# A change to a kernel

A Trainium2 kernel in raw Bass. Each change is traced through the code before it is run; then its result is given, and at the end why.

## The inputs

The reference program's inputs, by name, type and shape:

~~~text
x: float32 [50000, 64]
src: int32 [50000]
dst: int32 [50000]
edge_type_16: int32 [50000]
L0_gnn_weight: float32 [16, 64, 64]
L1_gnn_weight: float32 [8, 64, 64]
L1_gnn_w_comp: float32 [16, 8]
L1_gnn_h_bias: float32 [64]
L1_gnn_loop_weight: float32 [64, 64]
~~~

## The kernel

This version passes the check below. Parts that the changes do not touch are left out, as marked.

~~~python
from contextlib import ExitStack
import numpy as np
import concourse.bass as bass
from concourse import mybir
P = 128
D = 64
T = 4
RING = 4
A, B = 4, 4
WIN = 4
WINDOWS = ((0, 2), (40, 3), (80, WIN))
CUTS = tuple(n // RING for n, _ in WINDOWS[1:])
SHOWS_FROM = (6, 20, 10, 20)
SHOW_CUTS = tuple(sorted({*SHOWS_FROM, *CUTS}))
NG = 8
EPS = 1e-5
ALU = mybir.AluOpType
ACT = mybir.ActivationFunctionType
AX = mybir.AxisListType
F32 = mybir.dt.float32
BF16 = mybir.dt.bfloat16
I32 = mybir.dt.int32
I16 = mybir.dt.int16
U8 = mybir.dt.uint8
def padded_tiles(n):
    return -(-n // (P * NG)) * NG
class Step:
    def __init__(self, turn, u, total, past=0, least=None):
        self.fixed = isinstance(turn, int)
        self.turn, self.u, self.total, self.past = turn + u // RING, u % RING, total, past
        self.least = (turn if self.fixed else least) + u // RING
    def back(self, lag):
        return Step(self.turn, self.u - lag, self.total, self.past, self.least)
    @property
    def live(self):
        return not self.fixed or 0 <= RING * self.turn + self.u < self.total
    @property
    def n(self):
        return self.turn * RING + self.u
    def had(self, n):
        return not self.fixed or RING * self.turn + self.u >= n
    def count(self, each=1, ago=0):
        return (self.turn * RING + self.past * self.total + (self.u + 1 - ago)) * each
    def uses(self, each, ago=0):
        per_pass = (self.total - self.u + RING - 1) // RING
        return (self.turn + self.past * per_pass + (1 - ago)) * each
def window(s):
    n = RING * s.least + s.u
    return next(w for first, w in reversed(WINDOWS) if n >= first)
def shows(s):
    return s.live and s.least >= SHOWS_FROM[s.u]
def shown_before(s):
    if not isinstance(s.turn, int):
        return sum((s.turn - f if s.least >= f else 0) + (u < s.u and s.least >= f) for u, f in enumerate(SHOWS_FROM))
    return sum(max(0, s.turn - f + (u < s.u)) for u, f in enumerate(SHOWS_FROM))
def pipeline(eng, total, lags, step, past=0, head=1, cuts=()):
    end = total // RING
    written = -(-lags // RING)
    for s in range(RING * head):
        step(Step(s // RING, s % RING, total, past))
    first = head
    for cut in (*cuts, end):
        if cut > first:
            with eng.Fori(first, cut) as turn:
                for u in range(RING):
                    step(Step(turn, u, total, past, first))
        if cut < end:
            for n in range(RING * cut, RING * (cut + written)):
                step(Step(n // RING, n % RING, total, past))
        first = cut + written
    for s in range(RING * end, total + lags):
        step(Step(s // RING, s % RING, total, past))
def two_layer_rgcn(nc, x, src_cols, dst_rows, dst_cols, type_rows, type_cols, W0, V1, comp1, bias1, loop1, out):
    N = x.shape[0]
    R = W0.shape[0]
    NB = V1.shape[0]
    NT = padded_tiles(N)
    NF = N // P
    NR = N - NF * P
    ET = dst_cols.shape[1]
    QUADS = ET // T
    GROUPS = NT // NG
    TPP = dst_rows.shape[1] // P
    EP = type_rows.shape[1]
    WC = WIN * D
    LAST = (NT - 1) * D
    assert R == A * B and A == 4 and ET % T == 0 and D * 2 == P
    assert QUADS * T == NT and NF // T == QUADS - 1 and NF % T and NR
    with ExitStack() as ctx:
        def sb(name, shape, dt=F32):
            return ctx.enter_context(nc.sbuf_tensor(name, shape, dt))
        def psum(name, shape):
            return ctx.enter_context(nc.psum_tensor(name, shape, F32))
        def sem(name):
            return ctx.enter_context(nc.semaphore(name))
        mask_dram = nc.dram_tensor("mask_dram", [A, ET * P], BF16).ap()
        span_dram = nc.dram_tensor("span_dram", [2, ET], I32).ap()
        x1_dram = nc.dram_tensor("x1_dram", [P, NT * D], F32).ap()
        h1_dram = nc.dram_tensor("h1_dram", [P * NT, D], F32).ap()
# ... lines 100 to 109 left out
        src_h = sb("src_h", [P, ET], I32)
        dst_i = sb("dst_i", [P, ET], I32)
        low_i = sb("low_i", [P, ET], I32)
        low_f = sb("low_f", [P, ET])
        rel0 = sb("rel0", [P, ET])
        rel = sb("rel", [P, ET])
        drow = sb("drow", [ET // TPP, TPP, P], I32)
        lohi = sb("lohi", [ET // TPP, 2, TPP], I32)
        span = sb("span", [P, 2, ET], I32)
        wide = sb("wide", [P, ET], I32)
        widest = sb("widest", [P, 1], I32)
        passes = sb("passes", [P, 1], I32)
        off0 = sb("off0", [1, QUADS, T], I32)
        off = sb("off", [1, QUADS, T], I32)
        type_r = sb("type_r", [P, EP], I32)
        type_a = sb("type_a", [P, EP], I32)
        mask_r = sb("mask_r", [P, A, EP], BF16)
        type_c = sb("type_c", [P, ET], I32)
        type_b = sb("type_b", [P, ET], I32)
        is_b = sb("is_b", [P, ET, B], U8)
        w0 = sb("w0", [P, 2, B, D])
        w1 = sb("w1", [P, 2 * B, D])
        wt = sb("wt", [P, 2 * B, D])
        v1 = sb("v1", [P, NB, D])
        comp = sb("comp", [P, 2 * B, NB])
        loopw = sb("loopw", [P, 2, D])
        bias = sb("bias", [1, 2, D])
        ones = sb("ones", [1, P])
        reach = sb("reach", [1, ET], I32)
        passes1 = sb("passes1", [P, 1], I32)
        idx = sb("idx", [P, RING, T], I32)
        mask = sb("mask", [P, RING, 2, T * P], BF16)
        sel = sb("sel", [P, RING, T, B], U8)
        rows = sb("rows", [P, RING, T, D])
        x_part = sb("x_part", [P, RING, T, D])
        first_pass = sb("first_pass", [P, 1])
        sums = sb("sums", [P, RING, NG])
        mean = sb("mean", [P, RING, NG])
        spread = sb("spread", [P, RING, NG])
        std = sb("std", [P, RING, NG])
        rstd = sb("rstd", [P, RING, NG])
        total = sb("total", [P, 2, T])
        squares = sb("squares", [P, 2, T])
        negm = sb("negm", [P, 2, T])
        shift = sb("shift", [P, 2, T])
        twice = sb("twice", [P, 2, T, 2, D])
        masked = sb("masked", [P, 2, 2, T * P])
        scratch = sb("scratch", [P, 2, T, D])
        msg = sb("msg", [P, 2, T, D])
        rest = sb("rest", [P, 2, T, D])
        low = sb("low", [P, 2, T, D], BF16)
        hot = sb("hot", [P, 2, T, WIN * P], BF16)
        dense = sb("dense", [P, RING, NG * D])
        shown = sb("shown", [P, RING, NG * D])
        square_of_x1 = rows[:].rearrange("p (i r) t d -> p i (r t d)", i=2)
        hT_sb = masked[:].rearrange("p i q e -> p (i q) e")
        last_x1 = [shown[:, r] for r in range(RING)]
        last_x1 += [x_part[:, 2 * r:2 * r + 2].rearrange("p i t d -> p (i t d)") for r in range(2)]
        last_x1 += [w0[:].rearrange("k p b o -> k (p b o)")]
        ps_t = [psum(f"ps_t{i}", [P, T * P]) for i in range(2)]
        ps_y = [psum(f"ps_y{i}", [P, T, B, D]) for i in range(2)]
        ps_w = [psum(f"ps_w{i}", [P, 2, WC]) for i in range(2)]
        w0_in = sem("w0_in")
        const_in = sem("const_in")
        edges_in = sem("edges_in")
        src_in = sem("src_in")
        acc_zero = sem("acc_zero")
        zero_made = sem("zero_made")
        made = sem("made")
        c_dve = sem("c_dve")
        span_out = sem("span_out")
        span_in = sem("span_in")
        mask_out = sem("mask_out")
        ready = sem("ready")
        class Layer:
            def __init__(s, n):
                s.idx_in = [sem(f"idx_in{n}{i}") for i in range(RING)]
                s.mask_in = [sem(f"mask_in{n}{i}") for i in range(RING)]
                s.sel_in = [sem(f"sel_in{n}{i}") for i in range(RING)]
                s.rows_in = [[sem(f"rows_in{n}{i}{h}") for h in range(2)] for i in range(RING)]
                s.total_done = sem(f"total_done{n}")
                s.negm_done = sem(f"negm_done{n}")
                s.squares_done = sem(f"squares_done{n}")
                s.std_done = sem(f"std_done{n}")
                s.rstd_done = sem(f"rstd_done{n}")
                s.shift_done = sem(f"shift_done{n}")
                s.twice_done = sem(f"twice_done{n}")
                s.turned = sem(f"turned{n}")
                s.masked_done = sem(f"masked_done{n}")
                s.prod_done = sem(f"prod_done{n}")
                s.first_done = sem(f"first_done{n}")
# ... lines 201 to 218 left out
        layers = [Layer(0), Layer(1)]
        held = {name: sem(f"held_{name}") for name in ("pool", "sp", "dve")}
        x1_done = sem("x1_done")
        m_sum = sem("m_sum")
# ... lines 223 to 243 left out
        MOVES = 2 * len(WINDOWS)
        edge_tiles_by_window = [(T * n, T * quads_by_window[i + 1], w) for i, (n, w) in enumerate(WINDOWS)]
        acc_tiles = acc[:].rearrange("p (t d) -> p t d", d=D)
        quads = [Step(n // RING, n % RING, QUADS) for n in range(QUADS)]
        SHOWN = sum(shows(q) for q in quads)
        shown_by_place = [sum(shows(q) for q in quads[u::RING]) for u in range(RING)]
        assert GROUPS - SHOWN == len(last_x1)
        lowest = [NG * shown_before(q) for q in quads]
        REACHES = len(set(lowest))
        HT_LAG, ACC_LAG = 4, 6
        SHOW_LOAD_LAG, SHOW_STORE_LAG = 6, 9
        LAST_STORES = len(last_x1) + 1
        X_LAG = 4
        HALF_ACC = NT // 2 * D
        def dense_tiles(s):
            return dense[:, s.u].rearrange("p (t d) -> p t d", d=D)
        def halves(s):
            return s.turn * (RING // 2) + (s.u // 2 + 1)
        def loops(s):
            return ps_y[s.u % 2][:, 0:2].rearrange("n t b o -> n (t b o)").rearrange("n (j m) -> n j m", m=2 * D)
        def load_passes(eng, kind, layer):
            count = passes1 if layer else passes
            return nc.values_load(count[0:1, 0:1], engines=[kind], min_val=1, max_val=-(-NT // WINDOWS[0][1]) + layer,
                                  skip_runtime_bounds_check_because="a span of node tiles over WIN")
        def high(words):
            return words.bitcast(BF16).rearrange("... (d two) -> ... d two", two=2)[..., 1]
        def place_uses(w):
            return w.turn - SHOWS_FROM[w.u] + w.past * shown_by_place[w.u]
        def group_dram(table, n):
            return table[bass.ds(n * (NG * P), NG * P), :].rearrange("(t p) d -> p t d", p=P)
        def pass_start(eng, L, k):
            eng.wait_ge(L.start, k + 1)
        block = ctx.enter_context(nc.Block())
        @block.sync
        def _(sp):
# ... lines 279 to 285 left out
            sp.wait_ge(span_out, 16)
            sp.dma_start(span[0:1], span_dram.unsqueeze(0)).then_inc(span_in, 16)
            sp.dma_start(low_i[:], span_dram[0].unsqueeze(0).broadcast_to([P, ET])).then_inc(span_in, 16)
            sp.wait_ge(c_dve, 9)
            sp.dma_start(mask_dram.rearrange("a (q e) -> q a e", e=EP), mask_r[:]).then_inc(mask_out, 16)
            sp.wait_ge(mask_out, 16)
            def x_load(L, s):
                if not s.fixed or s.n < NF // T:
                    sp.dma_start(x_part[:, s.u],
                                 x[bass.ds(s.n * (T * P), T * P), :].rearrange("(t p) d -> p t d", p=P)).then_inc(L.x_in[s.u], 16)
                else:
                    sp.dma_start(x_part[:, s.u, 0:NF % T],
                                 x[s.n * T * P:NF * P, :].rearrange("(t p) d -> p t d", p=P)).then_inc(L.x_in[s.u], 16)
                    sp.dma_start(x_part[0:NR, s.u, NF % T], x[NF * P:N, :]).then_inc(L.x_tail, 16)
            def last_loads(s):
                first = RING * SHOWS_FROM[0]
                if s.fixed and s.n == first:
                    for u in range(RING):
                        sp.wait_ge(m_x1_out[u], 16 * ((GROUPS - u + RING - 1) // RING))
                        sp.wait_ge(m_h_out[u], 16 * ((GROUPS - u + RING - 1) // RING))
                    sp.wait_ge(m_acc, GROUPS)
                if s.fixed and first <= s.n < first + len(last_x1):
                    n = SHOWN + s.n - first
                    sp.dma_start(last_x1[s.n - first], x1_dram[:, n * NG * D:(n + 1) * NG * D]).then_inc(l_x1_in, 16)
            def show_loads(w):
                if shows(w):
                    if not w.fixed or w.turn > SHOWS_FROM[w.u]:
                        sp.wait_ge(f_out[w.u], place_uses(w) * 16)
                        sp.sem_inc(held["sp"], 1)
                    sp.dma_start(dense[:, w.u], x1_dram[:, bass.ds(shown_before(w) * (NG * D), NG * D)]
                                 ).then_inc(f_x1_in[w.u], 16)
            def show_stores(w):
                if shows(w):
                    sp.wait_ge(f_sum, shown_before(w) + (1 + w.past * SHOWN))
                    sp.sem_inc(held["sp"], 1)
                    tiles = dense[:, w.u].rearrange("p (t d) -> p t d", d=D)
                    sp.dma_start(group_dram(out, shown_before(w)), tiles).then_inc(f_out[w.u], 16)
            def edge_loads(L, layer, index):
                passes_r = load_passes(sp, mybir.EngineType.SP, layer)
                def step(s):
# ... lines 326 to 332 left out
                    if m.live:
# ... lines 334 to 336 left out
                        for p in range(2):
                            for a2 in range(2):
                                sp.dma_start(
                                    mask[a2 * D:a2 * D + D, m.u, p],
                                    mask_dram[2 * p + a2, bass.ds(m.n * (T * P), T * P)].unsqueeze(0)
                                    .broadcast_to([D, T * P])).then_inc(L.mask_in[m.u], 16)
                    if layer == 1:
                        last_loads(s)
# ... lines 345 to 358 left out
                with sp.Fori(0, passes_r) as k:
                    pass_start(sp, L, k)
                    pipeline(sp, QUADS, SHOW_STORE_LAG if layer else L.turn_lag + 1, step, k, head=L.head,
                             cuts=SHOW_CUTS if layer else ())
                    if layer == 1:
                        for u in range(RING):
# ... lines 365 to 371 left out
            def mid(s):
                b = s.back(3)
                if b.live:
                    if b.fixed and b.n == 0:
                        sp.wait_ge(x1_done, 1)
                    columns = bass.ds(b.n * (NG * D), NG * D)
                    if b.had(RING):
                        sp.wait_ge(m_acc, b.count(ago=RING))
                        sp.sem_inc(held["sp"], 1)
                    sp.dma_start(x1_dram[:, columns], acc[:, columns]).then_inc(m_x1_out[b.u], 16)
                    sp.wait_ge(m_h[b.u % 2], halves(b))
                    sp.sem_inc(held["sp"], 1)
                    sp.dma_start(h1_columns[:, columns], shown[:, b.u]).then_inc(m_h_out[b.u], 16)
            h1_columns = h1_dram.rearrange("(p t) d -> p (t d)", p=P)
            pipeline(sp, GROUPS, 3, mid, head=2)
            edge_loads(layers[1], 1, src_h)
            sp.wait_ge(l_out, 16 * LAST_STORES)
        @block.gpsimd
        def _(pool):
            nc.gpsimd.memset(loopw[:], 0.0).then_inc(made, 1)
            nc.gpsimd.memset(zero[:], 0.0).then_inc(zero_made, 1)
            nc.gpsimd.iota(iota_i[:], pattern=[[1, WIN * P]], base=0, channel_multiplier=0).then_inc(made, 1)
            nc.gpsimd.iota(row_i[:], pattern=[[0, 1]], base=0, channel_multiplier=1).then_inc(made, 1)
            nc.gpsimd.memset(eps[:], EPS).then_inc(made, 1)
            nc.gpsimd.memset(one[:], 1.0).then_inc(made, 1)
            nc.gpsimd.memset(first_pass[:], 1.0).then_inc(made, 1)
            nc.gpsimd.memset(ones[:], 1.0).then_inc(made, 1)
            nc.gpsimd.memset(acc[:, 0:HALF_ACC], 0.0).then_inc(acc_zero, 1)
            starts = [n for n in range(QUADS) if n == 0 or lowest[n] != lowest[n - 1]] + [QUADS]
            for n0, n1 in zip(starts, starts[1:]):
                nc.gpsimd.memset(reach[:, n0 * T:n1 * T], lowest[n0]).then_inc(reach_made, 1)
            def gathers(L, layer, table):
                passes_r = load_passes(pool, mybir.EngineType.Pool, layer)
                def gather(s):
                    if not s.live:
                        return
                    pool.wait_ge(L.idx_in[s.u], s.uses(16))
                    if s.had(RING):
                        pool.wait_ge(L.twice_done, s.count(ago=RING))
                    pool.sem_inc(held["pool"], 1)
                    for t in range(T):
                        nc.gpsimd.indirect_dma_start(
                            out=rows[:, s.u, t], out_offset=None, in_=table,
                            in_offset=bass.IndirectOffsetOnAxis(ap=idx[:, s.u, t:t + 1], axis=0),
                        ).then_inc(L.rows_in[s.u][t // 2], 16)
                with pool.Fori(0, passes_r) as k:
                    pass_start(pool, L, k)
                    pipeline(pool, QUADS, 0, gather, k, head=2)
            pool.wait_ge(ready, 1)
            gathers(layers[0], 0, x)
            def mid(n):
                if n < GROUPS:
                    if n >= RING:
                        pool.wait_ge(m_h[n % 2], (n - RING) // 2 + 1)
                    pool.wait_ge(m_mean, n + 1)
                    tiles = dense[:, n % RING].rearrange("p (t d) -> p t d", d=D)
                    nc.gpsimd.tensor_tensor(tiles, acc_tiles[:, n * NG:(n + 1) * NG],
                                            mean[:, n % RING].unsqueeze(2).broadcast_to([P, NG, D]),
                                            ALU.subtract).then_inc(m_cent, 1)
                h = n - 3
                if h >= 0 and h % 2:
                    r = h % RING
                    pool.wait_ge(m_rstd, h + 1)
                    if h >= RING:
                        pool.wait_ge(m_h_out[r], 16 * (h // RING))
                        pool.wait_ge(m_turned, h - RING + 1)
                    tiles = dense[:, r].rearrange("p (t d) -> p t d", d=D)
                    nc.gpsimd.tensor_tensor(shown[:, r].rearrange("p (t d) -> p t d", d=D), tiles,
                                            rstd[:, r].unsqueeze(2).broadcast_to([P, NG, D]),
                                            ALU.mult).then_inc(m_h[1], 1)
            for n in range(GROUPS + 3):
                mid(n)
            for u in range(RING):
                pool.wait_ge(m_h_out[u], 16 * ((GROUPS - u + RING - 1) // RING))
            gathers(layers[1], 1, h1_dram)
        @block.tensor
        def _(pe):
            def edge_products(L, weights, layer):
                passes_r = load_passes(pe, mybir.EngineType.PE, layer)
                def turn_rows(s):
                    pe.wait_ge(L.twice_done, s.count())
                    if s.had(2):
                        pe.wait_ge(L.masked_done, s.count(ago=2))
                    for t in range(T):
                        mm = pe.transpose(ps_t[s.u % 2][:, t * P:t * P + P],
                                          twice[:, s.u % 2, t].rearrange("e a d -> e (a d)"), ident[:])
                    mm.then_inc(L.turned, 1)
                def products(s):
                    pe.wait_ge(L.masked_done, s.count())
                    if s.had(2):
                        pe.wait_ge(L.chosen, s.count(each=B - 1, ago=2))
                    for t in range(T):
                        for p in range(2):
                            mm = pe.matmul(ps_y[s.u % 2][:, t].rearrange("e b o -> e (b o)"),
                                           masked[:, s.u % 2, p, t * P:t * P + P],
                                           weights(p), start=(p == 0), stop=(p == 1))
                    mm.then_inc(L.prod_done, 1)
                def windows(s):
                    pe.wait_ge(L.hot_done, s.count())
                    pe.wait_ge(L.low_done, s.count())
                    for h in range(2):
                        if s.had(1):
                            pe.wait_ge(L.added, s.count(each=T, ago=1) - (2 - 2 * h))
                        for j in range(2):
                            t = 2 * h + j
                            parts = high(msg[:, s.u % 2, t]), high(rest[:, s.u % 2, t]), low[:, s.u % 2, t]
                            for w in range(window(s)):
                                for n, part in enumerate(parts):
                                    mm = pe.matmul(ps_w[h][:, j, w * D:w * D + D],
                                                   hot[:, s.u % 2, t, w * P:w * P + P],
                                                   part, start=(n == 0), stop=(n == 2))
                        mm.then_inc(L.win_done, 1)
                def step(s):
                    turned, made_, won = s.back(L.turn_lag), s.back(L.prod_lag), s.back(L.win_lag)
                    if turned.live:
                        turn_rows(turned)
                    if made_.live:
                        products(made_)
                    if won.live:
                        windows(won)
                with pe.Fori(0, passes_r) as k:
                    pass_start(pe, L, k)
                    pipeline(pe, QUADS, L.win_lag, step, k, head=L.head, cuts=CUTS)
            pe.wait_ge(ready, 1)
            pe.wait_ge(w0_in, 16 * 4)
            edge_products(layers[0], lambda p: w0[:, p].rearrange("k b o -> k (b o)"), 0)
            pe.wait_ge(const_in, 16 * 9)
            def mid(s):
                t = s.back(3)
                if t.live:
                    pe.wait_ge(m_h[t.u % 2], halves(t))
                    if t.had(2):
                        pe.wait_ge(m_hT, t.count(ago=2))
                    for j in range(NG // 2):
                        mm = pe.transpose(ps_t[t.u % 2][:, j * P:j * P + P], shown[:, t.u, j * P:j * P + P], ident[:])
                    mm.then_inc(m_turned, 1)
                b = s.back(4)
                if b.live:
                    pe.wait_ge(m_hT, b.count())
                    if b.had(2):
                        pe.wait_ge(m_acc, b.count(ago=2))
                    for j in range(NG // 2):
                        pe.matmul(loops(b)[:, j], hT_sb[:, b.u, j * P:j * P + P],
                                  loopw[:].rearrange("k a o -> k (a o)"), start=True, stop=False)
                        mm = pe.matmul(loops(b)[:, j], ones[:], bias[:].rearrange("k a o -> k (a o)"),
                                       start=False, stop=True)
                    mm.then_inc(m_loop, 1)
            pipeline(pe, GROUPS, 4, mid, head=2)
            edge_products(layers[1], lambda p: w1[:, p * B:p * B + B].rearrange("k b o -> k (b o)"), 1)
        @block.scalar
        def _(act):
            w_split = W0.rearrange("(p a b) d o -> a d p b o", p=2, a=2)
            v_split = V1.rearrange("c d o -> d c o")
            comp_split = comp1.rearrange("(p a b) c -> a p b c", p=2, a=2)
            for a2 in range(2):
                for p in range(2):
                    act.dma_start(w0[a2 * D:a2 * D + D, p], w_split[a2, :, p]).then_inc(w0_in, 16)
            act.wait_ge(made, 7)
            for a2 in range(2):
                half_p = slice(a2 * D, a2 * D + D)
                for p in range(2):
                    act.dma_start(comp[half_p, p * B:p * B + B],
                                  comp_split[a2, p].unsqueeze(0).broadcast_to([D, B, NB])).then_inc(const_in, 16)
                act.dma_start(v1[half_p], v_split).then_inc(const_in, 16)
                act.dma_start(loopw[half_p, a2], loop1).then_inc(const_in, 16)
            act.dma_start(bias[:], bias1.unsqueeze(0).unsqueeze(0).broadcast_to([1, 2, D])).then_inc(const_in, 16)
            act.wait_ge(zero_made, 1)
            rest_acc = acc[:, HALF_ACC:]
            act.activation(rest_acc, zero[:, 0:1].broadcast_to([P, rest_acc.shape[1]]), ACT.Copy).then_inc(acc_zero, 1)
            act.wait_ge(ready, 1)
            def edge_scalars(L, layer):
                passes_r = load_passes(act, mybir.EngineType.Activation, layer)
                def total_rows(s):
                    for t in range(T):
                        if t % 2 == 0:
                            act.wait_ge(L.rows_in[s.u][t // 2], s.uses(8 * T))
                        a = act.activation(scratch[:, 0, t], rows[:, s.u, t], ACT.Copy,
                                           accum_out=total[:, s.u % 2, t:t + 1])
                    a.then_inc(L.total_done, 1)
                def negate(s):
                    act.wait_ge(L.total_done, s.count())
                    if s.had(2):
                        act.wait_ge(L.shift_done, s.count(ago=2))
                    act.activation(negm[:, s.u % 2], total[:, s.u % 2], ACT.Copy,
                                   scale=-1.0 / D).then_inc(L.negm_done, 1)
                def square(s):
                    act.wait_ge(L.negm_done, s.count())
                    for t in range(T):
                        a = act.activation(scratch[:, 1, t], rows[:, s.u, t], ACT.Square, bias=negm[:, s.u % 2, t:t + 1],
                                           accum_out=squares[:, s.u % 2, t:t + 1])
                    a.then_inc(L.squares_done, 1)
                def deviation(s):
                    act.wait_ge(L.squares_done, s.count())
                    if s.had(2):
                        act.wait_ge(L.rstd_done, s.count(ago=2))
                    act.activation(std[:, s.u % 2, 0:T], squares[:, s.u % 2], ACT.Sqrt,
                                   scale=1.0 / D, bias=eps[:]).then_inc(L.std_done, 1)
                def normalize(s):
                    act.wait_ge(L.shift_done, s.count())
                    if s.had(2):
                        act.wait_ge(L.turned, s.count(ago=2))
                    for t in range(T):
                        a = act.activation(twice[:, s.u % 2, t], rows[:, s.u, t].unsqueeze(1).broadcast_to([P, 2, D]), ACT.Relu,
                                           scale=rstd[:, s.u % 2, t:t + 1], bias=shift[:, s.u % 2, t:t + 1])
                    a.then_inc(L.twice_done, 1)
                def double(s):
                    for h in range(2):
                        act.wait_ge(L.rows_in[s.u][h], s.uses(8 * T))
                    if s.had(2):
                        act.wait_ge(L.turned, s.count(ago=2))
                    act.activation(twice[:, s.u % 2], rows[:, s.u].unsqueeze(2).broadcast_to([P, T, 2, D]),
                                   ACT.Relu).then_inc(L.twice_done, 1)
                def far(s):
                    if s.had(2):
                        act.wait_ge(L.win_done, s.count(each=2, ago=2))
                    nodes = window(s) * P
                    for t in range(T):
                        a = act.activation(hot[:, s.u % 2, t, 0:nodes], iota[:, 0:nodes], ACT.Abs,
                                           bias=rel[:, bass.ds(s.n * T + t, 1)])
                    a.then_inc(L.far_done, 1)
                def one_hot(s):
                    act.wait_ge(L.far_done, s.count())
                    tiles = hot[:, s.u % 2, :, 0:window(s) * P]
                    act.activation(tiles, tiles, ACT.Relu, scale=-1.0, bias=one[:]).then_inc(L.hot_done, 1)
                def first(s):
                    act.wait_ge(L.prod_done, s.count())
                    if s.had(2):
                        act.wait_ge(L.win_done, s.count(each=2, ago=2))
                    act.activation(msg[:, s.u % 2], ps_y[s.u % 2][:, :, 0], ACT.Copy).then_inc(L.first_done, 1)
# ... lines 601 to 622 left out
            def mid(s):
                q = s.back(1)
                if q.live:
                    act.wait_ge(m_cent, q.count())
                    if q.had(2):
                        act.wait_ge(m_spread, q.count(ago=2))
                    act.activation(square_of_x1[:, q.u % 2], dense[:, q.u], ACT.Square).then_inc(m_square, 1)
                c = s.back(HT_LAG)
                if c.live:
                    if c.had(RING):
                        act.wait_ge(m_loop, c.count(ago=RING))
                    act.wait_ge(m_turned, c.count())
                    act.activation(hT_sb[:, c.u], ps_t[c.u % 2][:], ACT.Relu).then_inc(m_hT, 1)
                e = s.back(ACC_LAG)
                if e.live:
                    act.wait_ge(m_loop, e.count())
                    act.wait_ge(m_x1_out[e.u], e.uses(16))
                    act.activation(acc[:, bass.ds(e.n * (NG * D), NG * D)],
                                   loops(e).rearrange("n j m -> n (j m)"), ACT.Copy).then_inc(m_acc, 1)
                b = s.back(2)
                if b.live:
                    act.wait_ge(m_spread, b.count())
                    if b.had(RING):
                        act.wait_ge(m_rstd, b.count(ago=RING))
                    act.activation(std[:, b.u], spread[:, b.u], ACT.Sqrt, scale=1.0 / D, bias=eps[:]).then_inc(m_std, 1)
            pipeline(act, GROUPS, ACC_LAG, mid, head=3)
            edge_scalars(layers[1], 1)
            for j, x1 in enumerate(last_x1):
                n = SHOWN + j
                tiles = x1.rearrange("p (t d) -> p t d", d=D)
                act.wait_ge(l_sum, j + 1)
                whole = min((n + 1) * NG, NF) - n * NG
                act.dma_start(out[n * NG * P:(n * NG + whole) * P, :].rearrange("(t p) d -> p t d", p=P),
                              tiles[:, 0:whole]).then_inc(l_out, 16)
                if whole < NG:
                    act.dma_start(out[NF * P:N, :], tiles[0:NR, whole]).then_inc(l_out, 16)
        @block.vector
        def _(dve):
            steps = [0]
            def done(ins):
                steps[0] += 1
                ins.then_inc(c_dve, 1)
                dve.wait_ge(c_dve, steps[0])
            dve.wait_ge(edges_in, 16 * 4)
            dve.wait_ge(src_in, 16)
            done(dve.tensor_reduce(lohi[:, 0], drow[:], AX.X, ALU.min))
            done(dve.tensor_scalar(lohi[:, 0], lohi[:, 0], P.bit_length() - 1, None, ALU.arith_shift_right))
            done(dve.tensor_reduce(lohi[:, 1], drow[:], AX.X, ALU.max))
            done(dve.tensor_scalar(lohi[:, 1], lohi[:, 1], P.bit_length() - 1, None, ALU.arith_shift_right))
            done(dve.tensor_scalar(type_a[:], type_r[:], B.bit_length() - 1, None, ALU.arith_shift_right))
            for a in range(A):
                done(dve.tensor_scalar(mask_r[:, a], type_a[:], float(a), None, ALU.is_equal))
            done(dve.tensor_scalar(type_b[:], type_c[:], B - 1, None, ALU.bitwise_and))
            for b in range(B):
                done(dve.tensor_scalar(is_b[:, :, b], type_b[:], float(b), None, ALU.is_equal))
            dve.wait_ge(made, 7)
            done(dve.tensor_copy(iota[:], iota_i[:]))
            done(dve.tensor_copy(row[:], row_i[:]))
            done(dve.tensor_scalar(ident[:], iota[:, 0:P], row[:, 0:1], None, ALU.is_equal))
            dve.wait_ge(span_in, 32)
            done(dve.tensor_tensor(wide[0:1], span[0:1, 1], span[0:1, 0], ALU.subtract))
            for e0, e1, w in edge_tiles_by_window:
                part = wide[0:1, e0:e1]
                by, bits = {2: (1, 1), 3: (171, 9), 4: (1, 2)}[w]
                assert all(by * n >> bits == n // w for n in range(NT))
                done(dve.tensor_scalar(part, part, by, None, ALU.mult))
                done(dve.tensor_scalar(part, part, bits, None, ALU.arith_shift_right))
            done(dve.tensor_reduce(widest[0:1], wide[0:1], AX.X, ALU.max))
            done(dve.tensor_scalar(passes[0:1], widest[0:1], 1, None, ALU.add))
            dve.nop().then_inc(layers[0].start, 1)
            dve.nop().then_inc(ready, 1)
            def edge_sums(L, layer):
                passes_r = load_passes(dve, mybir.EngineType.DVE, layer)
                def invert(s):
                    i = s.u % 2
                    dve.wait_ge(L.std_done, s.count())
                    if s.had(2):
                        dve.wait_ge(L.twice_done, s.count(ago=2))
                    dve.reciprocal(rstd[:, i, 0:T], std[:, i, 0:T]).then_inc(L.rstd_done, 1)
                def offset(s):
                    i = s.u % 2
                    dve.wait_ge(L.rstd_done, s.count())
                    dve.wait_ge(L.negm_done, s.count())
                    dve.tensor_tensor(shift[:, i], negm[:, i], rstd[:, i, 0:T], ALU.mult).then_inc(L.shift_done, 1)
                def mask_rows(s, p):
                    i = s.u % 2
                    if p == 0:
                        dve.wait_ge(L.turned, s.count())
                        dve.wait_ge(L.mask_in[s.u], s.uses(16 * 4))
                        if s.had(2):
                            dve.wait_ge(L.prod_done, s.count(ago=2))
                    m = dve.tensor_tensor(masked[:, i, p], ps_t[i][:], mask[:, s.u, p], ALU.mult)
                    if p:
                        m.then_inc(L.masked_done, 1)
                def choose(s, b):
                    i = s.u % 2
                    if b == 1:
                        dve.wait_ge(L.first_done, s.count())
                        dve.wait_ge(L.sel_in[s.u], s.uses(16))
                        dve.sem_inc(held["dve"], 1)
                    elif layer == 1:
                        dve.wait_ge(L.chosen, s.count(each=B - 1) - (B - b))
                        dve.sem_inc(held["dve"], 1)
                    dve.copy_predicated(msg[:, i], sel[:, s.u, :, b:b + 1].broadcast_to([P, T, D]),
                                        ps_y[i][:, :, b]).then_inc(L.chosen, 1)
                def split_rest(s):
                    i = s.u % 2
                    dve.wait_ge(L.chosen, s.count(each=B - 1))
                    dve.tensor_tensor(rest[:, i], msg[:, i], high(msg[:, i]), ALU.subtract).then_inc(L.rest_done, 1)
                def split_low(s):
                    i = s.u % 2
                    dve.wait_ge(L.rest_done, s.count())
                    dve.tensor_tensor(low[:, i], rest[:, i], high(rest[:, i]), ALU.subtract).then_inc(L.low_done, 1)
                def one_hot(s, t):
                    i = s.u % 2
                    if t == 0 and s.had(2):
                        dve.wait_ge(L.win_done, s.count(each=2, ago=2))
                    if t % 2:
                        dve.wait_ge(L.chosen, s.count(each=B - 1) - (1 - t // 2) - 1)
                    nodes = window(s) * P
                    h = dve.tensor_scalar(hot[:, i, t, 0:nodes], iota[:, 0:nodes], rel[:, bass.ds(s.n * T + t, 1)],
                                          None, ALU.is_equal)
                    if t == T - 1:
                        h.then_inc(L.hot_done, 1)
                def add_x(s):
                    dve.wait_ge(L.x_in[s.u], s.uses(16))
                    if s.fixed and s.n == NF // T:
                        dve.wait_ge(L.x_tail, (s.past + 1) * 16)
                    before = s.back(X_LAG)
                    if before.live:
                        dve.wait_ge(L.added, before.count(each=T))
                    if s.had(1):
                        dve.wait_ge(L.x_added, s.count(ago=1))
                    to = acc[:, bass.ds(s.n * (T * D), T * D)]
                    dve.scalar_tensor_tensor(to, x_part[:, s.u].rearrange("p t d -> p (t d)"), first_pass[:, 0:1],
                                             to, ALU.mult, ALU.add).then_inc(L.x_added, 1)
                def add_window(s, t, at):
                    if t % 2 == 0:
                        dve.wait_ge(L.win_done, s.count(each=2) - (1 - t // 2))
                    before = s.back(1 - X_LAG)
                    if layer == 0 and t == 0 and before.live:
                        dve.wait_ge(L.x_added, before.count())
                    if s.had(1) or t > 0:
                        dve.wait_ge(L.added, s.count(each=T) - (T - t))
                    columns = window(s) * D
                    to = acc[:, bass.ds(at, columns)]
                    dve.tensor_tensor(to, ps_w[t // 2][:, t % 2, 0:columns], to, ALU.add).then_inc(L.added, 1)
                def show(w):
                    dve.wait_ge(L.added, w.count(each=T))
                    dve.wait_ge(f_x1_in[w.u], (place_uses(w) + 1) * 16)
                    tiles = dense[:, w.u]
                    dve.scalar_tensor_tensor(tiles, acc[:, bass.ds(shown_before(w) * (NG * D), NG * D)], 0.0, tiles,
                                             ALU.max, ALU.add).then_inc(f_sum, 1)
                def step(s):
# ... lines 777 to 821 left out
                with dve.Fori(0, passes_r) as k:
                    for e0, e1, w in edge_tiles_by_window:
                        by = float(w * P) if layer else float(-w * P)
                        dve.tensor_scalar(rel[:, e0:e1], rel[:, e0:e1], by, None, ALU.add).then_inc(L.moved, 1)
                        part = off[:, e0 // T:e1 // T]
                        dve.tensor_scalar(part, part, w * D, LAST, ALU.add, ALU.min).then_inc(L.moved, 1)
                    dve.wait_ge(L.moved, (k + 1) * MOVES + (0 if layer else k))
                    pipeline(dve, QUADS, L.add_lag, step, k, head=L.head, cuts=SHOW_CUTS if layer else CUTS)
                    dve.wait_ge(L.added, (k + 1) * (QUADS * T))
                    if layer == 0:
                        dve.wait_ge(L.x_added, (k + 1) * QUADS)
                        dve.memset(first_pass[:], 0.0).then_inc(L.moved, 1)
                        dve.wait_ge(L.moved, (k + 1) * (MOVES + 1))
                    else:
                        dve.wait_ge(f_sum, (k + 1) * SHOWN)
                        dve.wait_ge(l_x1_in, (k + 1) * (16 * len(last_x1)))
# ... lines 838 to 840 left out
            done(dve.scalar_tensor_tensor(rel0[:], low_f[:], float(-P), rel[:], ALU.mult, ALU.add))
            by_quad = span[0:1, 0].rearrange("p (q t) -> p q t", t=T)
            done(dve.tensor_scalar(off0[:], by_quad, D, None, ALU.mult))
            for e0, e1, w in edge_tiles_by_window:
                done(dve.tensor_scalar(rel0[:, e0:e1], rel0[:, e0:e1], float(w * P), None, ALU.add))
                done(dve.tensor_scalar(off0[:, e0 // T:e1 // T], off0[:, e0 // T:e1 // T], w * D, None, ALU.subtract))
            done(dve.tensor_copy(rel[:], rel0[:]))
            done(dve.tensor_copy(off[:], off0[:]))
            done(dve.tensor_scalar(wide[:], src_i[:], P - 1, None, ALU.bitwise_and))
            done(dve.tensor_scalar(wide[:], wide[:], NT, None, ALU.mult))
            done(dve.tensor_scalar(src_h[:], src_i[:], P.bit_length() - 1, None, ALU.arith_shift_right))
            done(dve.tensor_tensor(src_h[:], src_h[:], wide[:], ALU.add))
            dve.wait_ge(reach_made, REACHES)
            done(dve.tensor_tensor(reach[:], span[0:1, 0], reach[:], ALU.subtract))
            done(dve.tensor_reduce(widest[0:1], reach[:], AX.X, ALU.min))
            done(dve.tensor_scalar(widest[0:1], widest[0:1], 0, None, ALU.is_lt))
            done(dve.tensor_scalar(passes1[0:1], passes[0:1], 2, None, ALU.is_ge))
            done(dve.tensor_tensor(passes1[0:1], passes1[0:1], widest[0:1], ALU.max))
            done(dve.tensor_tensor(passes1[0:1], passes1[0:1], passes[0:1], ALU.add))
            dve.wait_ge(const_in, 16 * 9)
            for c in range(NB):
                to = w1 if c == 0 else wt
                done(dve.tensor_tensor(to[:], v1[:, c].unsqueeze(1).broadcast_to([P, 2 * B, D]),
                                       comp[:, :, c:c + 1].broadcast_to([P, 2 * B, D]), ALU.mult))
                if c:
                    done(dve.tensor_tensor(w1[:], w1[:], wt[:], ALU.add))
            dve.wait_ge(acc_zero, 2)
            edge_sums(layers[0], 0)
            dve.nop().then_inc(x1_done, 1)
            def mid(s):
                q, h = s.back(3), s.back(4)
                if q.live:
                    dve.wait_ge(m_square, q.count())
                    if q.had(RING):
                        dve.wait_ge(m_std, q.count(ago=RING))
                    dve.tensor_reduce(spread[:, q.u], square_of_x1[:, q.u % 2].rearrange("p (t d) -> p t d", d=D),
                                      AX.X, ALU.add).then_inc(m_spread, 1)
                if s.live:
                    if s.had(RING):
                        dve.wait_ge(m_mean, s.count(ago=RING))
                    dve.tensor_reduce(sums[:, s.u], acc_tiles[:, bass.ds(s.n * NG, NG)], AX.X, ALU.add).then_inc(m_sum, 1)
                if h.live:
                    dve.wait_ge(m_std, h.count())
                    if h.had(RING):
                        dve.wait_ge(m_h[h.u % 2], halves(h.back(RING)))
                    dve.reciprocal(rstd[:, h.u], std[:, h.u]).then_inc(m_rstd, 1)
                if s.live:
                    if s.had(RING):
                        dve.wait_ge(m_cent, s.count(ago=RING))
                    dve.wait_ge(m_sum, s.count())
                    dve.tensor_scalar(mean[:, s.u], sums[:, s.u], 1.0 / D, None, ALU.mult).then_inc(m_mean, 1)
                if h.live and h.u % 2 == 0:
                    dve.wait_ge(m_rstd, h.count())
                    if h.had(RING):
                        dve.wait_ge(m_h_out[h.u], h.uses(16, ago=1))
                        dve.wait_ge(m_turned, h.count(ago=RING))
                    dve.tensor_tensor(shown[:, h.u].rearrange("p (t d) -> p t d", d=D), dense_tiles(h),
                                      rstd[:, h.u].unsqueeze(2).broadcast_to([P, NG, D]), ALU.mult).then_inc(m_h[0], 1)
            pipeline(dve, GROUPS, 4, mid, head=2)
            done(dve.tensor_scalar(rel[:], rel0[:], -1.0, None, ALU.mult))
# ... lines 901 to 903 left out
            edge_sums(layers[1], 1)
            for j, x1 in enumerate(last_x1):
                columns = slice((SHOWN + j) * NG * D, (SHOWN + j + 1) * NG * D)
                dve.scalar_tensor_tensor(x1, acc[:, columns], 0.0, x1, ALU.max, ALU.add).then_inc(l_sum, 1)
_OUTS = [((50000, 64), "float32")]
def kernel(x, src, dst, edge_type_16, L0_gnn_weight, L1_gnn_weight, L1_gnn_w_comp, L1_gnn_h_bias, L1_gnn_loop_weight):
# ... lines 910 to 918 left out
    arrays = {
        "x": x, "src_cols": cols[0], "dst_rows": filled[1].reshape(-1, T * P), "dst_cols": cols[1],
        "type_rows": filled[2].reshape(P, -1), "type_cols": cols[2],
        "W0": L0_gnn_weight, "V1": L1_gnn_weight, "comp1": L1_gnn_w_comp, "bias1": L1_gnn_h_bias,
        "loop1": L1_gnn_loop_weight,
    }
    arrays = {f"in_{k}": np.ascontiguousarray(v) for k, v in arrays.items()}
    nc = bacc.Bacc("TRN2", target_bir_lowering=False, num_devices=1)
    args = [nc.dram_tensor(k, v.shape, mybir.dt.from_np(v.dtype), kind="ExternalInput").ap() for k, v in arrays.items()]
    args += [nc.dram_tensor(f"out_{i}", s, mybir.dt.from_np(np.dtype(d)), kind="ExternalOutput").ap()
             for i, (s, d) in enumerate(_OUTS)]
    two_layer_rgcn(nc, *args)
    r = run_bass_kernel_spmd(nc, [arrays], core_ids=[0])
    return r.results[0]["out_0"]
~~~

## The check

Each version is built for the chip and then run in the instruction-level simulator with its race detector on. The run must end, and the outputs must be finite and agree with the reference within bounds. A version can fail by a data race, a semaphore race, a deadlock, NaN or inf, wrong values, a read of memory that it has not written, or a refusal by the build. The simulator fills memory that was never written with NaN and refuses most reads of bytes that still belong to an earlier tile.

## Change 1, to the kernel above

~~~diff
--- before.py
+++ after.py
@@ -133,8 +133,10 @@
         v1 = sb("v1", [P, NB, D])
         comp = sb("comp", [P, 2 * B, NB])
         loopw = sb("loopw", [P, 2, D])
-        bias = sb("bias", [1, 2, D])
-        ones = sb("ones", [1, P])
+        bias = sb("bias", [P, D])
+        bias_rest = sb("bias_rest", [P, D])
+        bias_parts = sb("bias_parts", [P, NG, D], BF16)
+        part_rows = sb("part_rows", [P, P], BF16)
         reach = sb("reach", [1, ET], I32)
         passes1 = sb("passes1", [P, 1], I32)
         idx = sb("idx", [P, RING, T], I32)
@@ -171,6 +173,7 @@
         ps_w = [psum(f"ps_w{i}", [P, 2, WC]) for i in range(2)]
         w0_in = sem("w0_in")
         const_in = sem("const_in")
+        bias_made = sem("bias_made")
         edges_in = sem("edges_in")
         src_in = sem("src_in")
         acc_zero = sem("acc_zero")
@@ -395,11 +398,15 @@
             nc.gpsimd.memset(eps[:], EPS).then_inc(made, 1)
             nc.gpsimd.memset(one[:], 1.0).then_inc(made, 1)
             nc.gpsimd.memset(first_pass[:], 1.0).then_inc(made, 1)
-            nc.gpsimd.memset(ones[:], 1.0).then_inc(made, 1)
             nc.gpsimd.memset(acc[:, 0:HALF_ACC], 0.0).then_inc(acc_zero, 1)
             starts = [n for n in range(QUADS) if n == 0 or lowest[n] != lowest[n - 1]] + [QUADS]
             for n0, n1 in zip(starts, starts[1:]):
                 nc.gpsimd.memset(reach[:, n0 * T:n1 * T], lowest[n0]).then_inc(reach_made, 1)
+            nc.gpsimd.memset(bias_parts[:], 0.0).then_inc(bias_made, 1)
+            nc.gpsimd.memset(part_rows[:], 0.0).then_inc(bias_made, 1)
+            pool.wait_ge(bias_made, 2)
+            for r in range(0, 3 * D // 2, D // 2):
+                nc.gpsimd.memset(part_rows[r:r + 1], 1.0).then_inc(bias_made, 1)
             def gathers(L, layer, table):
                 passes_r = load_passes(pool, mybir.EngineType.Pool, layer)
                 def gather(s):
@@ -496,6 +503,7 @@
             pe.wait_ge(w0_in, 16 * 4)
             edge_products(layers[0], lambda p: w0[:, p].rearrange("k b o -> k (b o)"), 0)
             pe.wait_ge(const_in, 16 * 9)
+            pe.wait_ge(bias_made, 8)
             def mid(s):
                 t = s.back(3)
                 if t.live:
@@ -510,11 +518,11 @@
                     pe.wait_ge(m_hT, b.count())
                     if b.had(2):
                         pe.wait_ge(m_acc, b.count(ago=2))
+                    pe.matmul(loops(b).rearrange("n j m -> n (j m)"), part_rows[:],
+                              bias_parts[:].rearrange("k t o -> k (t o)"), start=True, stop=False)
                     for j in range(NG // 2):
-                        pe.matmul(loops(b)[:, j], hT_sb[:, b.u, j * P:j * P + P],
-                                  loopw[:].rearrange("k a o -> k (a o)"), start=True, stop=False)
-                        mm = pe.matmul(loops(b)[:, j], ones[:], bias[:].rearrange("k a o -> k (a o)"),
-                                       start=False, stop=True)
+                        mm = pe.matmul(loops(b)[:, j], hT_sb[:, b.u, j * P:j * P + P],
+                                       loopw[:].rearrange("k a o -> k (a o)"), start=False, stop=True)
                     mm.then_inc(m_loop, 1)
             pipeline(pe, GROUPS, 4, mid, head=2)
             edge_products(layers[1], lambda p: w1[:, p * B:p * B + B].rearrange("k b o -> k (b o)"), 1)
@@ -526,7 +534,7 @@
             for a2 in range(2):
                 for p in range(2):
                     act.dma_start(w0[a2 * D:a2 * D + D, p], w_split[a2, :, p]).then_inc(w0_in, 16)
-            act.wait_ge(made, 7)
+            act.wait_ge(made, 6)
             for a2 in range(2):
                 half_p = slice(a2 * D, a2 * D + D)
                 for p in range(2):
@@ -534,7 +542,7 @@
                                   comp_split[a2, p].unsqueeze(0).broadcast_to([D, B, NB])).then_inc(const_in, 16)
                 act.dma_start(v1[half_p], v_split).then_inc(const_in, 16)
                 act.dma_start(loopw[half_p, a2], loop1).then_inc(const_in, 16)
-            act.dma_start(bias[:], bias1.unsqueeze(0).unsqueeze(0).broadcast_to([1, 2, D])).then_inc(const_in, 16)
+            act.dma_start(bias[:], bias1.unsqueeze(0).broadcast_to([P, D])).then_inc(const_in, 16)
             act.wait_ge(zero_made, 1)
             rest_acc = acc[:, HALF_ACC:]
             act.activation(rest_acc, zero[:, 0:1].broadcast_to([P, rest_acc.shape[1]]), ACT.Copy).then_inc(acc_zero, 1)
@@ -675,7 +683,7 @@
             done(dve.tensor_scalar(type_b[:], type_c[:], B - 1, None, ALU.bitwise_and))
             for b in range(B):
                 done(dve.tensor_scalar(is_b[:, :, b], type_b[:], float(b), None, ALU.is_equal))
-            dve.wait_ge(made, 7)
+            dve.wait_ge(made, 6)
             done(dve.tensor_copy(iota[:], iota_i[:]))
             done(dve.tensor_copy(row[:], row_i[:]))
             done(dve.tensor_scalar(ident[:], iota[:, 0:P], row[:, 0:1], None, ALU.is_equal))
@@ -864,6 +872,13 @@
                                        comp[:, :, c:c + 1].broadcast_to([P, 2 * B, D]), ALU.mult))
                 if c:
                     done(dve.tensor_tensor(w1[:], w1[:], wt[:], ALU.add))
+            dve.wait_ge(bias_made, 5)
+            for i, r in enumerate(range(0, 3 * D // 2, D // 2)):
+                words = bias if i == 0 else bias_rest
+                wide_words = (high(words[:]) if i < 2 else words[:])[r:r + 1].unsqueeze(1).broadcast_to([1, NG, D])
+                dve.tensor_copy(bias_parts[r:r + 1], wide_words).then_inc(bias_made, 1)
+                if i < 2:
+                    done(dve.tensor_tensor(bias_rest[:], words[:], high(words[:]), ALU.subtract))
             dve.wait_ge(acc_zero, 2)
             edge_sums(layers[0], 0)
             dve.nop().then_inc(x1_done, 1)
~~~

### Trace

1. The hunks in order:
 - Buffers: `bias` goes from [1, 2, D] to [P, D] and `ones` goes away. New are `bias_rest` [P, D], `bias_parts` [P, NG, D] BF16 and `part_rows` [P, P] BF16.
 - Semaphores: `bias_made` is new.
 - Pool: the `ones` memset goes (one `made` fewer). Two zero memsets, a wait at 2 and three row memsets arrive.
 - PE: a wait on `bias_made` at 8. The bias product moves to the front of the group as one matmul of 512 columns, and the four loop matmuls take `start=False, stop=True`.
 - ACT: `made` 7 becomes 6, and the bias DMA fills [P, D].
 - DVE: `made` 7 becomes 6, and a three-trip splitting loop comes before `edge_sums(layers[0], 0)`.

2. Space. Removed are 512 B of `bias` and 512 B of `ones` per partition, since a tensor on one partition still reserves its bytes on all. Added are 256 + 256 + 8*64*2 = 1024 + 128*2 = 256, so 1792 B, a growth of 768 B. Lines 100 to 109 hold further declarations (`acc`, `iota`, `zero` and more). With NT = 392, `acc` alone is at least 100352 B, and the printed buffers bring the sum to roughly 200 KB. The exact total cannot be formed, so a refusal for space is a small open risk.

3. Does `made` still reach its waits? The printed increments are `loopw`, `iota_i`, `row_i`, `eps`, `one`, `first_pass`: six. Both printed waits ask for 6, which is every increment, so all six instructions are complete at each wait. `first_pass` and `eps` remain covered. Nothing printed names `ones` any more.

4. `const_in`: for each a2 there are two `comp` loads, one `v1` and one `loopw`, so 2 * 4 = 8, plus one bias load, 9. DVE and PE wait for 16 * 9, the full total, so intermediate DMA counts cannot satisfy it. The new source is `bias1.unsqueeze(0).broadcast_to([P, D])`, a repeated source, which is legal; the destination names all 128 partitions once. `bias` is therefore fully written before DVE reads it.

5. `bias_made` by hand. Pool: `bias_parts` zeroed gives 1, `part_rows` zeroed gives 2, then `pool.wait_ge(bias_made, 2)`. `range(0, 96, 32)` gives r = 0, 32, 64, hence 3, 4, 5. DVE waits for 5, then three `tensor_copy` give 6, 7, 8. PE waits for 8.
 Can DVE's increments meet Pool's wait at 2? DVE does not increment until the count is 5, and Pool passes 2 long before that. Can anything else fill the 5? Only Pool increments up to there. Each threshold has one set of increments, and 8 is the total. No cycle arises: Pool's memsets come before `pool.wait_ge(ready, 1)`, DVE needs nothing from PE here, and PE waits only after layer 0.

6. Are the row memsets ordered behind the zeroing? The wait at 2 lies between them. The Trainium skill's GPSIMD page says consecutive Pool instructions are no barrier between cores, but the completion semaphore is, and it is used. The DVE writes into `bias_parts` rows follow the wait at 5, so the zeros cannot land over them.

7. DVE loop, trip i = 0, r = 0. `words` is `bias`; `high(words[:])` bitcasts [P, 64] fp32 to [P, 128] bf16 and takes the odd halves, [P, 64]; row 0 becomes [1, 1, 64] broadcast to [1, 8, 64]. The destination `bias_parts[0:1]` is [1, 8, 64]. Then `done(...)` writes `bias_rest = bias - high(bias)` on every partition and waits on `c_dve`.
 Trip i = 1, r = 32: the copy reads `high(bias_rest)` row 32, ordered behind the write by the `done` wait. Input and output both start at partition 32. Then `bias_rest` loses its high half in place, element by element: fp32 in and out at one address, with the second operand inside the same word.
 Trip i = 2, r = 64: `words[:]` is fp32 and is cast into BF16 row 64; no subtraction follows. All start partitions are 0, 32 or 64.

8. Is there a hazard in trip 1? `dve.tensor_copy(bias_parts[32:33], ...)` reads `bias_rest` row 32, and the next instruction overwrites all of `bias_rest` with no wait between. This is a write after a read on one engine. The Trainium skill's VectorE page names the read after a write as unsafe without a semaphore; for this opposite order it describes a strict FIFO engine and a drain that the next operation normally awaits. The earlier instruction has 512 elements on a single partition and starts first. The second instruction reads its own operands, runs them through the pipe and only then writes. The reader streams ahead, so the old value is taken. A detector that asks for a semaphore even here would object; `dve.wait_ge(m_mean, s.count(ago=RING))` before rewriting `sums` shows that the code elsewhere waits for such a reader. The page does not settle the detector's rule, so this stays the main residue.

9. Do values agree? The truncated high half, the truncated high half of the remainder and the last remainder hold 8 significant bits each, so their sum restores the fp32 bias. `part_rows` has ones in partitions 0, 32, 64 across all 128 columns and zeros elsewhere. The product is parts 0 + 1 + 2 on every output row, the same for each of the 8 tiles. Remaining rows are 0 times 0, not NaN, thanks to the zeroing.

10. PSUM. `loops(b)` is `ps_y[...][:, 0:2]`: 2 * 4 * 64 = 512 fp32 = 2048 B, flattened [P, 512], one bank at the front of a 4 KiB tensor. The wide matmul with `start=True` clears the bank's bits, writes all 512 columns and sets their bits. For j = 0 to 3, `loops(b)[:, j]` covers 128 columns with `start=False`, so each adds onto set bits. No second start follows in the group. The skill's PSUM page says `last_mm` has no effect on the bits, so the stop at j = 0 leaves them set for j = 1. TensorE writes land in issue order, so the bias comes first without a semaphore.

11. Operand rules: lhsT [128, 128] BF16 and rhs [128, 512] BF16 match in type, and 512 output columns is the limit, not above it. The loop matmuls remain fp32 with K = 128. The mixture of types occurs between instructions, with fp32 accumulation in PSUM.

12. Waits around the group: `pe.wait_ge(m_hT, b.count())` and `pe.wait_ge(m_acc, b.count(ago=2))` both stand before the wide matmul. For b = 0, 1 no `m_acc` wait applies; the layer 0 readers of `ps_y` finished before `x1_done` and the normalising chain behind `m_hT`. For b = 2, `m_acc` at 1 frees the first bank. For b = 48, the last of 49 groups, `m_acc` at 47 frees it. `mm.then_inc(m_loop, 1)` sits on the last loop matmul, so ACT reads the completed sum.

13. Weighing: counts, shapes, bits and initial writes close. The riskiest new access is PE's read of `bias_parts` and `part_rows`, closed by `pe.wait_ge(bias_made, 8)`. The in-place `bias_rest` update behind an unawaited copy is a possible objection, and the space total a lesser one. The forecast is that the version should pass.

Verdict before the run: it passes the check (chance of passing: 75 in 100).

### Result

The version failed with a data race.

~~~text
RaceCondition: Single-core race (core 0)
WRITE(bias_rest) without proper synchronization with prior op READ(bias_rest) which is DVE instruction #66, but this WRITE is only synchronized with DVE instructions through #65.
Prior Instruction I-10754 : DVE TensorCopy wait:S[c_dve]>=64 out=[dt.bfloat16@bias_parts_set+16384:[[512, 1], [1, 512]]] in=[dt.bfloat16@bias_rest_set+4097:[[128, 1], [0, 8], [2, 64]]]  update:S[bias_made]++1
Current Instruction I-10755 : DVE TensorTensor out=[dt.float32@bias_rest_set:[[64, 128], [1, 64]]] in=[dt.float32@bias_rest_set:[[64, 128], [1, 64]], dt.bfloat16@bias_rest_set+1:[[128, 128], [2, 64]]] op=AluOpType.subtract  update:S[c_dve]++1
~~~

## Why change 1 failed

Another version passed the same check. Against the failing version:

~~~diff
--- before.py
+++ after.py
@@ -522,7 +522,7 @@
                               bias_parts[:].rearrange("k t o -> k (t o)"), start=True, stop=False)
                     for j in range(NG // 2):
                         mm = pe.matmul(loops(b)[:, j], hT_sb[:, b.u, j * P:j * P + P],
-                                       loopw[:].rearrange("k a o -> k (a o)"), start=False, stop=True)
+                                       loopw[:].rearrange("k a o -> k (a o)"), start=False, stop=j == NG // 2 - 1)
                     mm.then_inc(m_loop, 1)
             pipeline(pe, GROUPS, 4, mid, head=2)
             edge_products(layers[1], lambda p: w1[:, p * B:p * B + B].rearrange("k b o -> k (b o)"), 1)
@@ -878,6 +878,7 @@
                 wide_words = (high(words[:]) if i < 2 else words[:])[r:r + 1].unsqueeze(1).broadcast_to([1, NG, D])
                 dve.tensor_copy(bias_parts[r:r + 1], wide_words).then_inc(bias_made, 1)
                 if i < 2:
+                    dve.wait_ge(bias_made, 6 + i)
                     done(dve.tensor_tensor(bias_rest[:], words[:], high(words[:]), ALU.subtract))
             dve.wait_ge(acc_zero, 2)
             edge_sums(layers[0], 0)
~~~

In the loop's second trip (i = 1, r = 32) `words` is `bias_rest`. `dve.tensor_copy(bias_parts[r:r + 1], wide_words)` reads the high halves of its row 32 and increments only `bias_made`. The next DVE instruction, `done(dve.tensor_tensor(bias_rest[:], words[:], high(words[:]), ALU.subtract))`, overwrites all of `bias_rest` and carries no wait on that increment. `done` waits on `c_dve` after its own instruction, so it orders the subtract behind the previous `done` step but never behind the copy. The message says exactly this: READ is DVE #66, the WRITE is synchronised only through #65.

The rule comes from the message: here the DVE write over bytes that an earlier DVE instruction reads needs a completed wait or an explicit drain. In trip 0 the copy reads `bias` and the subtract writes `bias_rest`, so nothing conflicts.

The repair's `dve.wait_ge(bias_made, 6 + i)` waits for 7 in trip 1: five Pool increments, then the copies of trips 0 and 1. That is a cure, since the copy has completed before the write starts. The passing version also sets `stop` only on the last loop matmul; the message says nothing of that line, and the runs do not show whether it was needed.

Whether a chip would be harmed is unclear. The VectorE page describes a drain between operations and measures stale same-engine reads after writes; it does not state the opposite order. Not run on a chip.

The trace in hindsight. Step 8 found the very pair and then excused it: "The reader streams ahead, so the old value is taken." It left the detector's rule open and the trace still forecast a pass, although the check counts a data race as a failure. It had itself noted that `sums` is rewritten only after `dve.wait_ge(m_mean, s.count(ago=RING))`. The code waits likewise for same-engine readers in `invert`: `dve.wait_ge(L.shift_done` is absent there, but `offset` feeds the chain behind `L.twice_done`, which is waited on. Those waits pointed to the rule before the run. Step 13 then ranked the pair as a mere "possible objection".

Step 1 speaks of the bias product moving to the front, which is right. In step 8 the strict FIFO wording, which is not on the VectorE page that the step credits with it, proves only start order, not completion.

To carry over. When an added DVE instruction overwrites in place a buffer that the DVE instruction just before it reads, find the wait from which that reader's completion follows, or an explicit drain; a wait that covers only older instructions or program order does not satisfy this race detector.
